# A change to a kernel

A Trainium2 kernel in raw Bass. Each change is traced through the code before it is run; then its result is given, and at the end why.

## The inputs

From the reference program:

~~~python
kernel_name = 'mk_gnn_resnorm_d4_gnn_r64_6b2bac'
~~~

The reference program's inputs, by name, type and shape:

~~~text
x: float32 [128, 768]
src: int32 [2048]
dst: int32 [2048]
edge_attr_32: float32 [2048, 32]
edge_type_3: int32 [2048]
node_type_6: int32 [128]
L0_gnn_W1: float32 [768, 6144]
L0_gnn_a_src1: float32 [8, 768]
L0_gnn_a_dst1: float32 [8, 768]
L0_gnn_b1: float32 [6144]
L0_gnn_W2: float32 [6144, 768]
L0_gnn_a_src2: float32 [1, 768]
L0_gnn_a_dst2: float32 [1, 768]
L0_gnn_b2: float32 [768]
L1_gnn_W_type: float32 [6, 768, 768]
L1_gnn_b_type: float32 [6, 768]
L1_gnn_msg_W1: float32 [1536, 768]
L1_gnn_msg_b1: float32 [768]
L1_gnn_msg_W2: float32 [768, 768]
L1_gnn_msg_b2: float32 [768]
L1_gnn_edge_W1: float32 [32, 192]
L1_gnn_edge_b1: float32 [192]
L1_gnn_edge_W2: float32 [192, 1]
L1_gnn_edge_b2: float32 [1]
L1_gnn_agg_W1: float32 [768, 768]
L1_gnn_agg_b1: float32 [768]
L1_gnn_agg_W2: float32 [768, 768]
L1_gnn_agg_b2: float32 [768]
L1_gnn_out_W: float32 [768, 768]
L1_gnn_out_b: float32 [768]
L1_gnn_ln_g: float32 [768]
L1_gnn_ln_b: float32 [768]
L2_gnn_W1: float32 [768, 2048]
L2_gnn_a1_src: float32 [4, 512]
L2_gnn_a1_dst: float32 [4, 512]
L2_gnn_b1: float32 [2048]
L2_gnn_W2: float32 [2048, 768]
L2_gnn_a2_src: float32 [1, 768]
L2_gnn_a2_dst: float32 [1, 768]
L2_gnn_b2: float32 [768]
L3_gnn_W1: float32 [3, 768, 768]
L3_gnn_q1: float32 [768, 4]
L3_gnn_k1: float32 [768, 4]
L3_gnn_b1: float32 [768]
L3_gnn_W2: float32 [3, 768, 768]
L3_gnn_q2: float32 [768, 1]
L3_gnn_k2: float32 [768, 1]
L3_gnn_b2: float32 [768]
~~~

## The kernel

This version passes the check below. Parts that the changes do not touch are left out, as marked.

~~~python
from contextlib import ExitStack
import concourse.bass as bass
from concourse import mybir
F32 = mybir.dt.float32
F32R = mybir.dt.float32r
BF16 = mybir.dt.bfloat16
F16 = mybir.dt.float16
I32 = mybir.dt.int32
U32 = mybir.dt.uint32
ALU = mybir.AluOpType
ACT = mybir.ActivationFunctionType
P = 128
D = 768
KT = D // P
HALF = D // 2
# ... lines 16 to 20 left out
REL = 3
H0 = 8
H2 = 4
# ... lines 24 to 35 left out
CHUNK = 3 * D
NB = H0 * KT + H2 * (C2 // P) + 2 * KT
def build(nc, io, out):
    ctx = ExitStack()
    with ctx:
        def sb(name, shape, dt=F32):
# ... lines 42 to 53 left out
        L0W1, L0W2 = {}, {}
        for i in range(H0 + LAG):
            if i < H0:
                for a in range(2):
                    L0W1[i, a] = add(w1[:, 3 * a:3 * a + 3, i * D:(i + 1) * D])
            if i >= LAG:
                for a in range(2):
                    k = (i - LAG) * KT + 3 * a
                    L0W2[i - LAG, a] = add(w2[:, k:k + 3, :])
# ... lines 63 to 68 left out
        L1D = {}
        for name in ("msg_W2", "agg_W1", "agg_W2", "out_W"):
            for a in range(2):
                L1D[name, a] = add(tiles(io["L1_gnn_" + name])[:, 3 * a:3 * a + 3, :])
        w1, w2 = tiles(io["L2_gnn_W1"]), tiles(io["L2_gnn_W2"])
        L2W1, L2W2 = {}, {}
        for i in range(H2):
            for a in range(2):
                L2W1[i, a] = add(w1[:, 3 * a:3 * a + 3, i * C2:(i + 1) * C2])
        for i in range(H2):
            for a in range(2):
                k = i * (C2 // P) + 2 * a
                L2W2[i, a] = add(w2[:, k:k + 2, :])
        L3W = {}
        for layer in (1, 2):
            for r in range(REL):
                wr = tiles(io[f"L3_gnn_W{layer}"][r])
                for a in range(2):
                    L3W[layer, r, a] = add(wr[:, 3 * a:3 * a + 3, :])
        N = len(chunks)
        SPLIT = [(L0W1[FIRST, 0], h) for h in range(2)]
        SPLIT += [(L0W1[i, a], h) for i in range(FIRST + 1, H0) for a in range(2) for h in range(2)]
        SPLIT += [(L1D["out_W", a], h) for h in range(2) for a in range(2)]
        for layer in (1, 2):
            SPLIT += [(L3W[layer, r, a], h) for r in range(REL - 1) for a in range(2) for h in range(2)]
        r = REL - 1
        SPLIT[-8:-8] = [(L3W[1, r, a], h) for h in range(2) for a in range(2)]
        raw = sb("raw", [P, RAW, CHUNK])
        X = sb("X", [P, D])
# ... lines 98 to 100 left out
        G = sb("G", [P, 6, D])
# ... lines 102 to 107 left out
        iota = sb("iota", [P, REL * P], I32)
        iota16 = sb("iota16", [P, REL * P], F16)
        iotap = sb("iotap", [P, 1], I32)
        cnt3 = sb("cnt3", [P, REL, P])
        far3 = sb("far3", [P, REL, P])
# ... lines 113 to 131 left out
        qkn = sb("qkn", [P, 10, REL])
# ... lines 133 to 141 left out
        xhi = parts[:, 4 * CHUNK:4 * CHUNK + D]
        xlo = parts[:, 4 * CHUNK + D:4 * CHUNK + 2 * D]
# ... lines 144 to 149 left out
        hid = G[:, 0:4, :].rearrange("p a b -> p (a b)").rearrange("p (t c) -> p t c", t=ET)
# ... lines 151 to 153 left out
        rows = G[:, :, :].rearrange("p a b -> p (a b)").bitcast(I32)
# ... lines 155 to 157 left out
        junk = tmp[:, 2, :]
        sc, wt, wtT = (att[:, j, :] for j in range(3))
        HP, AC, TP, SB = (ps(name) for name in ("HP", "AC", "TP", "SB"))
        def two(pair):
            return pair[:, :, 0:HALF]
# ... lines 163 to 166 left out
        def gather_pair(t):
            return (TP, HP, SB)[t % 3]
# ... lines 169 to 174 left out
        def half(buf, h):
            return buf[:, h * HALF:(h + 1) * HALF]
        def block_of(pair, c):
            return pair[:, c // 3, (c % 3) * P:(c % 3 + 1) * P]
# ... lines 179 to 183 left out
        def typed_until(engine, k):
# ... lines 185 to 187 left out
            else:
                engine.wait_ge(used, L1T[t, a] + 1)
# ... lines 190 to 194 left out
        used = sem("used")
        made = {}
        def ev(name):
            if name not in made:
                made[name] = sem(name)
            return made[name]
        RN = REL * P
# ... lines 202 to 209 left out
        def scores_of(r):
            return Hs[:, :, :].rearrange("p a b -> p (a b)").rearrange("p (v r n) -> p v r n", v=H3, r=REL)[:, :, r, :]
        def bank_r(r):
            return SB[:, 0, :] if r == 1 else AC[:, 1, :]
        G0, G0F, G2, G2F = 0, H0, H0 + 1, H0 + 1 + H2
        NG = G2F + 1
        FINALS = (G0F, G2F)
        def width(g):
            return C2 if G2 <= g < G2F else D
        def inner(g):
            return g if g <= G0F else g - 1
        def arow(g):
            return [G[:, 2 * (g % 3) + j, 0:width(g)] for j in range(2)]
# ... lines 223 to 228 left out
        def hbuf(g):
            return Hs[:, g % 2, 0:width(g)]
        def dot_of(g, j):
            return alph[:, g % 2, j:j + 1]
        def hbank(g):
            return HP[:, g % 2, :]
        def elbuf(g):
            return elT[:, inner(g) % 3, 0:width(g)]
        def lag(g):
            return LAG if g < G0F else H2
        def shape_of(n):
            _, k, c = chunks[n].shape
            return k, c
        def w_of(n):
            k, c = shape_of(n)
            return raw[:, n % RAW, 0:k * c].rearrange("p (k c) -> p k c", k=k)
        def hi_of(k):
            return whi[:, k % PARTS, :, :]
        def lo_of(k):
            return wlo[:, k % PARTS, :, :]
# ... lines 249 to 251 left out
        def chunk_part(n):
            return 0 if n in [L1D["out_W", 0]] + [L0W1[i, 0] for i in range(H0)] + [L3W[y, r, 0] for y in (1, 2) for r in range(REL)] else 1
# ... lines 254 to 263 left out
        def _(sp):
            def chunk(n):
# ... lines 266 to 269 left out
                if n >= RAW:
                    sp.wait_ge(used, n - RAW + 1)
# ... lines 272 to 274 left out
            def load_arow(g):
# ... lines 276 to 279 left out
                if g < G0F:
                    a, b = io["L0_gnn_a_src1"][g], io["L0_gnn_a_dst1"][g]
                elif g == G0F:
                    a, b = io["L0_gnn_a_src2"][0], io["L0_gnn_a_dst2"][0]
                elif g < G2F:
# ... lines 285 to 287 left out
                src, dst = arow(g)
                sp.dma_start(src, bc(a)).then_inc(ev(f"arow{g % 3}"), 16)
                sp.dma_start(dst, bc(b)).then_inc(ev(f"arow{g % 3}"), 16)
# ... lines 291 to 293 left out
            for n in range(N):
                for g in range(4, G0F + 1):
                    if n == L0W1[g - 3, 1] + RAW + 2:
                        sp.wait_ge(ev("dots"), g - 2)
# ... lines 298 to 301 left out
                if n == L1T[2, 0]:
                    sp.wait_ge(ev("summed"), H0)
                    sp.dma_start(bty, io["L1_gnn_b_type"]).then_inc(ev("ld_bty"), 16)
                if n == L1T[3, 1]:
                    sp.wait_ge(used, L0W2[6, 1] + 1)
                    sp.dma_start(b2row, io["L1_gnn_msg_b2"].rearrange("(a n) -> a n", a=1)).then_inc(ev("ld_b2row"), 16)
                if n == L1T[4, 0]:
                    sp.wait_ge(ev("dots"), G0F + 1)
# ... lines 310 to 315 left out
                if n == L1D["msg_W2", 0]:
# ... lines 317 to 328 left out
                if n == L2W2[1, 0]:
                    sp.wait_ge(ev("dots"), G2 + 1)
                    load_arow(G2 + 3)
                if n == L2W2[2, 0]:
                    sp.wait_ge(ev("dots"), G2 + 2)
                    load_arow(G2F)
# ... lines 335 to 337 left out
                if n == 2:
                    sp.dma_start(bst[0:H0 * KT, :], rows_of("L0_gnn_b1")).then_inc(ev("ld_bst"), 16)
                    sp.dma_start(bst[H0 * KT:64, :], rows_of("L2_gnn_b1")).then_inc(ev("ld_bst"), 16)
# ... lines 341 to 352 left out
            sp.wait_ge(ev("dots"), NG)
            sp.dma_start(G[:, 4, :], bc(io["L3_gnn_q2"].rearrange("d a -> (d a)"))).then_inc(ev("ld_qk2"), 16)
            sp.dma_start(G[:, 5, :], bc(io["L3_gnn_k2"].rearrange("d a -> (d a)"))).then_inc(ev("ld_qk2"), 16)
# ... lines 356 to 360 left out
        def _(pe):
            def wait_chunk(n):
                pe.wait_ge(raw_landed[n % RAW], 16 * (n // RAW + 1))
            def dense(outs, left, n, kts, start, stop, mid=None, halves_out=None):
                k, c = shape_of(n)
                w = w_of(n)
                if n < PIECED:
                    for j, kt in enumerate(kts):
                        if j < 2:
                            pe.wait_ge(ev(f"piece{n}{j}"), 16)
                        else:
                            wait_chunk(n)
                        for o, (a, b) in outs:
                            last = pe.matmul(o, left(kt), w[:, j, a:b], start=start and j == 0, stop=stop and j == k - 1)
                    last.then_inc(used, 1)
                    return
                wait_chunk(n)
                for i, (o, (a, b)) in enumerate(outs):
                    for j, kt in enumerate(kts):
                        if i == len(outs) - 1 and j == k - 1 and mid:
                            mid()
                        last = pe.matmul(o, left(kt), w[:, j, a:b], start=start and j == 0, stop=stop and j == k - 1)
# ... lines 383 to 398 stand in the diff
                    last.then_inc(used, 1)
            def dense_split(pair, n):
                a = chunk_part(n)
                for h in range(2):
                    split_half(pair[:, h, 0:HALF], n, h, a == 0, a == 1)
            def keep_busy(n, bank):
                for _ in range(n):
                    pe.matmul(bank[:, 0:P], ones[:, :], ident[:, :], start=True, stop=True)
            def left_x(kt):
                return xT[:, kt * P:(kt + 1) * P]
            def halves(pair):
                return [(pair[:, h, 0:HALF], (h * HALF, (h + 1) * HALF)) for h in range(2)]
            def transpose_half(k, src, h):
                if k == 0:
# ... lines 413 to 424 left out
            def w1(g, a, n, k, mid=None):
                if a == 0 and g not in (G0, G2) and not (g == G2 + 1):
                    pe.wait_ge(ev("h_out"), inner(g) if g < G0F else inner(g) - 1)
                if g in (G0, G2):
                    xt_ready(k, a)
                o = halves(HP) if width(g) == D else [(hbank(g), (0, C2))]
                if (n, 0) in SPLIT:
                    if g == FIRST and a == 0:
                        pe.wait_ge(ev("x_lo"), 1)
                    dense_split(HP, n)
# ... lines 435 to 454 left out
            def aggregate_T(g):
# ... lines 456 to 458 left out
                for k in range(width(g) // P):
                    last = pe.matmul(block_of(TP, k), hbuf(g)[:, k * P:(k + 1) * P], wtT, start=True, stop=True)
                last.then_inc(ev("summed"), 1)
            def w2(g, a, n, first, final, mid=None):
# ... lines 463 to 466 left out
                k, _ = shape_of(n)
                def left(kt):
                    return elbuf(g)[:, kt * P:(kt + 1) * P]
                dense(halves(AC), left, n, range(k * a, k * a + k), first and a == 0, final and a == 1, mid,
                      "h2_half" if final and a == 1 else None)
# ... lines 472 to 478 left out
            def gat_sum(g):
                pe.wait_ge(ev("turned_out"), g + 1)
                pe.wait_ge(ev("final_out"), 2 if g == G0F else 4)
                for h in range(2):
                    pe.matmul(HP[:, h, 0:HALF], wtT, half(hbuf(g), h), start=False, stop=True)\
                      .then_inc(ev("summed_h"), 1)
            def gat_x(g):
                pe.wait_ge(ev("x_biased"), 1 if g == G0F else 2)
                pe.wait_ge(ev("h_out"), inner(g - 1) + 1)
                for h in range(2):
                    pe.matmul(HP[:, h, 0:HALF], ident[:, :], half(X[:, :], h), start=True, stop=False)
            def count_edges():
                pe.wait_ge(ev("onehots"), ET)
                for t in range(ET):
                    last = pe.matmul(AC[:, 0, 0:REL * P], ohd[:, t, :], ohk[:, t, :], start=t == 0, stop=t == ET - 1)
                last.then_inc(ev("counted"), 1)
            def edge_transposes(q):
                if q == 0:
                    pe.wait_ge(ev("ld_edge"), 16 * 5)
                    pe.wait_ge(ev("z"), H0)
# ... lines 499 to 529 left out
            w2(0, 0, L0W2[0, 0], True, False)
            aggregate_T(1)
            spread(2)
            w2(0, 1, L0W2[0, 1], False, False)
            for g in range(3, H0):
# ... lines 535 to 538 left out
                w2(g - LAG, 0, L0W2[g - LAG, 0], False, False)
                spread(g)
                w2(g - LAG, 1, L0W2[g - LAG, 1], False, False)
            turn(H0 - 1)
            w2(H0 - 2, 0, L0W2[H0 - 2, 0], False, False)
            aggregate_T(H0 - 1)
            w2(H0 - 2, 1, L0W2[H0 - 2, 1], False, False)
            edge_transposes(0)
            edge_transposes(1)
            w2(H0 - 1, 0, L0W2[H0 - 1, 0], False, False)
            edge_transposes(2)
            edge_transposes(3)
            w2(H0 - 1, 1, L0W2[H0 - 1, 1], False, True)
            edge_hidden(0)
            edge_hidden(1)
            spread(G0F)
            gat_x(G0F)
            edge_hidden(2)
            edge_hidden(3)
            turn(G0F)
            edge_hidden(4)
            gat_sum(G0F)
# ... lines 561 to 564 left out
            for h in range(2):
                pe.matmul(AC[:, h, 0:HALF], tyo[:, :], half(bty, h), start=True, stop=False)
# ... lines 567 to 570 left out
            def typed(t, a, h):
                o, x, stop = AC[:, h, 0:HALF], xm[t % 2], t == TYPES - 1 and a == 1
# ... lines 573 to 598 left out
            for t in range(TYPES):
                if t < TYPES - 1:
                    for a in range(2):
                        typed(t, a, 0)
                        typed(t, a, 1).then_inc(used, 1)
                else:
                    typed(t, 0, 0)
                    typed(t, 1, 0)
                    typed(t, 0, 1).then_inc(used, 1)
                    turn_nodes(0)
                    typed(t, 1, 1).then_inc(used, 1)
# ... lines 610 to 619 left out
            def left_h(kt):
                return hT[:, kt * P:(kt + 1) * P]
            for a in range(2):
                pe.wait_ge(ev("hT"), a + 1)
                dense(halves(HP), left_h, L1M[a], range(3 * a, 3 * a + 3), a == 0, a == 1)
# ... lines 625 to 647 left out
            def scatter(s):
                pe.wait_ge(ev("r_hi"), s + 1)
                pe.wait_ge(ev("r_lo"), s + 1)
                for h in range(2):
                    for m in range(2):
                        last = pe.matmul(AC[:, h, 0:HALF], ohe[:, s, :], half(el[:, 2 * (s % 2) + m, :], h),
# ... lines 654 to 666 left out
            def product_T(j, pair, n0, right):
                for c in range(KT):
                    for kt in range(KT):
                        n = n0 + kt // 3
                        if c == 0:
                            if kt % 3 == 0:
                                wait_chunk(n)
                            if j == 1 and kt % 3 == 0:
                                pe.wait_ge(ev("chain0"), kt // 3 + 1)
                            if j == 2:
                                pe.wait_ge(ev("chain1"), kt + 1)
                        last = pe.matmul(block_of(pair, c), w_of(n)[:, kt % 3, c * P:(c + 1) * P], right[:, kt * P:(kt + 1) * P],
                                         start=kt == 0, stop=kt == KT - 1)
                        if c == KT - 1 and kt == 2:
                            last.then_inc(used, 1)
                    if c == 2:
                        last.then_inc(ev(f"product{j}"), 1)
                last.then_inc(used, 1)
            transposes(2, tmp[:, 0, :])
            n0 = L1D["msg_W2", 0]
            for a in range(2):
                wait_chunk(n0 + a)
                xt_ready(2, a)
                for c in range(KT):
                    for kt in range(3 * a, 3 * a + 3):
                        last = pe.matmul(block_of(SB, c), w_of(n0 + a)[:, kt % 3, c * P:(c + 1) * P], xm[0][:, kt * P:(kt + 1) * P],
                                         start=False, stop=kt == KT - 1, skip_group_check=True)
                    if a and c == 2:
                        last.then_inc(ev("product0"), 1)
                last.then_inc(used, 1)
            product_T(1, HP, L1D["agg_W1", 0], xm[1])
            product_T(2, TP, L1D["agg_W2", 0], xm[0])
# ... lines 699 to 706 stand in the diff
                g = G2 + i
                w1(g, 0, L2W1[i, 0], 3)
                if i >= 1:
                    spread(g - 1)
                if i >= 2:
                    aggregate_T(g - 2)
                w1(g, 1, L2W1[i, 1], 3)
                if i >= 1:
                    turn(g - 1)
            g = G2 + H2 - 1
            w2(G2, 0, L2W2[0, 0], True, False)
            spread(g)
            aggregate_T(g - 1)
            w2(G2, 1, L2W2[0, 1], False, False)
            turn(g)
            w2(G2 + 1, 0, L2W2[1, 0], False, False)
            aggregate_T(g)
            w2(G2 + 1, 1, L2W2[1, 1], False, False)
            for i in (2, 3):
                for a in range(2):
                    w2(G2 + i, a, L2W2[i, a], False, i == 3)
# ... lines 728 to 736 stand in the diff
                    pe.wait_ge(ev("x_lo"), 3)
                else:
                    pe.wait_ge(ev("xrT_out"), r)
                for k in range(KT):
                    last = pe.transpose(block_of(TP, k), G[:, r, k * P:(k + 1) * P], ident[:, :])
                last.then_inc(ev("xrT"), 1)
            def xr_scores(r):
                pe.wait_ge(ev("xrT_out"), r + 1)
                for k in range(KT):
                    last = pe.matmul(AC[:, 0, r * 8:(r + 1) * 8], G[:, 3, k * P:(k + 1) * P], qk[:, k, :],
                                     start=k == 0, stop=k == KT - 1)
                last.then_inc(ev("qk_dot"), 1)
            def spread_r(r):
                pe.wait_ge(ev("qk_out"), r + 1)
                if r == 1:
                    pe.wait_ge(ev("xr_out"), 2)
# ... lines 753 to 758 left out
            def turn3(v):
# ... lines 760 to 762 left out
                for r in range(REL):
                    last = pe.transpose(SB[:, v % 2, r * P:(r + 1) * P], weight3(v)[:, r * P:(r + 1) * P], ident[:, :])
                last.then_inc(ev("turned3"), 1)
            def sum3(v):
                pe.wait_ge(ev("turned3_out"), v + 1)
                h, c = v // 2, (v % 2) * C3
                for r in range(REL):
                    last = pe.matmul(HP[:, h, c:c + C3], weight3_T(v)[:, r * P:(r + 1) * P],
                                     G[:, r, v * C3:(v + 1) * C3], start=r == 0, stop=r == REL - 1)
# ... lines 772 to 774 left out
            product_chunk(HP, 1, 0, 0)
            product_chunk(HP, 1, 0, 1)
# ... lines 777 to 780 left out
            pe.wait_ge(ev("xr_out"), 1)
            def late_half(h, a):
                split_half(HP[:, h, 0:HALF], L3W[1, REL - 1, a], h, a == 0, a == 1)
            def late_T(h):
                pe.wait_ge(ev("xr_out"), REL + h)
                pe.wait_ge(ev("xrT_out"), 2)
                for k in range(3 * h, 3 * h + 3):
                    last = pe.transpose(block_of(TP, k), G[:, 2, k * P:(k + 1) * P], ident[:, :])
# ... lines 789 to 800 left out
            for h in range(2):
                pe.wait_ge(ev("xrT_out"), REL + h)
                for k in range(3 * h, 3 * h + 3):
                    last = pe.matmul(AC[:, 0, 16:24], G[:, 3, k * P:(k + 1) * P], qk[:, k, :], start=k == 0, stop=k == KT - 1)
# ... lines 805 to 816 left out
            for r in range(REL - 1):
                for a in range(2):
                    product_chunk((HP, SB)[r], 2, r, a)
            def spread2(r0, r1, bank, n):
                pe.wait_ge(ev("qk_out"), n)
# ... lines 822 to 830 left out
            def sum2(r0, r1, pair, h, n):
                pe.wait_ge(ev("turned2_out"), n)
                for r in range(r0, r1):
                    last = pe.matmul(pair[:, h, 0:HALF], weight3_T(H3)[:, r * P:(r + 1) * P], half(G[:, r, :], h),
                                     start=r == r0, stop=r == r1 - 1)
                last.then_inc(ev("early_sum" if r0 == 0 else "summed_h"), 1)
            pe.wait_ge(ev("xr_out"), REL + 2)
            xt_ready(4, 0)
            dense(halves(HP), left_x, L3W[2, 2, 0], range(0, 3), True, False)
            spread2(0, 2, AC[:, 0, :], 4)
            xt_ready(4, 1)
            dense(halves(HP), left_x, L3W[2, 2, 1], range(3, 6), False, True, None, "xr_half")
            turn2(0, 2, AC[:, 1, :], 1)
# ... lines 844 to 849 left out
            keep_busy(2, AC[:, 1, :])
            pe.wait_ge(ev("xr_out"), REL + 5)
            for h in range(2):
                sum2(2, 3, HP, h, 2)
        @block.scalar
        def _(act):
# ... lines 856 to 858 left out
            def hi(n, h):
                k = SPLIT.index((n, h))
                act.wait_ge(raw_landed[n % RAW], 16 * (n // RAW + 1))
                if k >= PARTS:
                    if SPLIT[k - PARTS][1] == 0:
                        act.wait_ge(ev("first_half"), first_halves(k - PARTS))
                    else:
                        act.wait_ge(used, SPLIT[k - PARTS][0] + 1)
                act.activation(hi_of(k), half_of(k), ACT.Copy).then_inc(ev("hi_made"), 1)
            def x_hi(k):
                for h in range(2):
                    act.wait_ge(ev("ts_out"), 2 * k + h + 1)
                    act.activation(half(xhi, h), TP[:, h, 0:HALF], ACT.Copy).then_inc(ev("x_hi"), 1)
# ... lines 872 to 882 left out
            def norm_half(k, last=False, summed=False):
                act.wait_ge(ev("shift"), k)
                src = HP[:, 1, 0:HALF] if summed else half(X[:, :], 1)
                act.activation(half(X[:, :], 1), src, ACT.Identity, bias=mv[:, 4:5], scale=mv[:, 3:4])\
                   .then_inc(ev("normed1" if last else "ts_src1"), 1)
            def h_out(g, n):
                act.wait_ge(used, n + 1)
                if g == 1:
                    act.wait_ge(ev("bst"), 1)
                if g in (G2, G2 + 1):
                    act.wait_ge(used, L1T[TYPES - 1, 1] + 1)
                    act.wait_ge(ev("summed_h"), 2)
                elif inner(g) >= 2:
                    act.wait_ge(ev("summed"), inner(g) - 1)
                o, i = (cols(hbuf(g)), two(HP)) if width(g) == D else (hbuf(g), hbank(g))
                act.activation(o, i, ACT.Copy).then_inc(ev("h_out"), 1)
            def final_out(g, n):
                f = 0 if g == G0F else 1
                act.wait_ge(ev("summed"), inner(g - 1) + 1)
                for h in range(2):
                    if h == 0:
# ... lines 904 to 909 stand in the diff
                c = width(g)
                act.activation(tmp[:, 1, 0:c], tmp[:, 1, 0:c], ACT.Exp).then_inc(ev("elu_exp"), 1)
            def ea_out(q):
                act.wait_ge(ev("ea_T"), q + 1)
                act.activation(ea_T(q)[0:EA, :], TP[0:EA, q % 2, :], ACT.Copy).then_inc(ev("ea_out"), 1)
            def hid_out(n):
                act.wait_ge(ev("edge_hidden"), n + 1)
                if n == 0:
                    act.wait_ge(ev("dots"), H0)
                act.activation(hid[:, 2 * n:2 * n + 2, :], hidden_bank(n)[:, 0:2 * H4].rearrange("p (t c) -> p t c", t=2), ACT.Relu)\
                   .then_inc(ev("hid_out"), 1)
            def edge_weights():
                act.wait_ge(ev("ew_dot"), 1)
# ... lines 923 to 932 left out
            act.activation(xhi, xT[:, :], ACT.Copy).then_inc(ev("x_hi"), 1)
# ... lines 934 to 948 left out
            for g in range(3, H0):
                turned_out(g - 1)
                if g < H0 - 1:
                    hi_chunk(L0W1[g + 1, 0])
                h_out(g, L0W1[g, 1])
                if g < H0 - 1:
# ... lines 955 to 957 left out
            turned_out(H0 - 1)
            elu_exp(H0 - 1)
            for q in range(4):
                if q == 3:
                    act.wait_ge(used, L0W2[5, 1] + 1)
# ... lines 963 to 965 left out
            final_out(G0F, L0W2[H0 - 1, 1])
            for n in range(2):
                hid_out(n)
            expo(G0F)
            hid_out(2)
            turned_out(G0F)
# ... lines 972 to 1002 left out
            for h in range(2):
                if h == 0:
                    typed_until(act, TYPED.index((TYPES - 1, 1, 0)))
                else:
                    act.wait_ge(used, L1T[TYPES - 1, 1] + 1)
                act.activation(half(tmp[:, 0, :], h), AC[:, h, 0:HALF], ACT.Copy).then_inc(ev("nodes"), 1)
                act.wait_ge(ev("nodes_T"), h + 1)
                act.activation(half(hT, h), TP[:, h, 0:HALF], ACT.Copy).then_inc(ev("hT"), 1)
            act.wait_ge(used, L1M[1] + 1)
            act.activation(cols(pq[:, 0, :]), two(HP), ACT.Copy).then_inc(ev("pq_hi"), 1)
# ... lines 1013 to 1027 left out
            act.activation(half(tmp[:, 0, :], 0), AC[:, 0, 0:HALF], ACT.Copy).then_inc(ev("ts_src0"), 1)
            xt_half(2, 0, xm[0])
            for h in range(2):
                for a in range(2):
                    hi(L1D["out_W", a], h)
            for h in range(2):
                if h == 0:
                    act.wait_ge(ev("product0"), 1)
                else:
                    act.wait_ge(used, L1D["msg_W2", 1] + 1)
                act.activation(half(xm[1], h), SB[:, h, 0:HALF], ACT.Copy).then_inc(ev("chain0"), 1)
            for h in range(2):
                if h == 0:
                    act.wait_ge(ev("product1"), 1)
                else:
                    act.wait_ge(used, L1D["agg_W1", 1] + 1)
                for c in range(3 * h, 3 * h + 3):
                    act.activation(xm[0][:, c * P:(c + 1) * P], block_of(HP, c), ACT.Relu, bias=biasT[:, 64 + c:65 + c])\
                       .then_inc(ev("chain1"), 1)
            for h in range(2):
                act.wait_ge(ev("joined"), h + 1)
                act.activation(half(xhi, h), half(xm[1], h), ACT.Copy).then_inc(ev("x_hi"), 1)
            norm_half(2)
            xt_half(3, 0)
            for i in range(H2):
# ... lines 1053 to 1060 left out
            g = G2 + H2 - 1
# ... lines 1062 to 1065 left out
            for a in range(2):
                for h in range(2):
                    hi(L3W[1, 0, a], h)
            final_out(G2F, L2W2[H2 - 1, 1])
            expo(G2F)
            turned_out(G2F)
            norm_half(3, summed=True)
            def xrT_out(r):
# ... lines 1074 to 1076 left out
                act.activation(cols(G[:, 3, :]), two(TP), ACT.Copy).then_inc(ev("xrT_out"), 1)
# ... lines 1078 to 1083 left out
            x_hi(4)
            for a in range(2):
                for h in range(2):
                    hi(L3W[1, 1, a], h)
            for r in range(REL - 1):
                act.wait_ge(used, L3W[1, r, 1] + 1)
                if r == 0:
                    act.wait_ge(ev("dots"), NG)
                act.activation(cols(G[:, r, :]), two((HP, SB)[r]), ACT.Copy).then_inc(ev("xr_out"), 1)
                if r == 0:
                    xrT_out(0)
                if r == 0:
                    hi(L3W[1, 2, 0], 0)
                    hi(L3W[1, 2, 1], 0)
            hi(L3W[1, 2, 0], 1)
            xrT_out(1)
            hi(L3W[1, 2, 1], 1)
            for h in range(2):
                if h == 0:
                    act.wait_ge(ev("first_half"), first_halves(SPLIT.index((L3W[1, 2, 1], 0))))
                else:
                    act.wait_ge(used, L3W[1, 2, 1] + 1)
                act.activation(half(G[:, 2, :], h), HP[:, h, 0:HALF], ACT.Copy).then_inc(ev("xr_out"), 1)
            for h in range(2):
                act.wait_ge(ev("xrT"), REL + h)
                if h == 0:
                    act.wait_ge(ev("qk_dot"), 2)
                act.activation(half(G[:, 3, :], h), TP[:, h, 0:HALF], ACT.Copy).then_inc(ev("xrT_out"), 1)
            for a in range(2):
                for h in range(2):
                    hi(L3W[2, 0, a], h)
# ... lines 1115 to 1123 left out
            x_hi(5)
            for h in range(2):
                act.wait_ge(ev("x_lo"), 4 + h)
                act.activation(half(xT[:, :], h), TP[:, h, 0:HALF], ACT.Copy).then_inc(ev(f"xt{h}"), 1)
            for a in range(2):
                for h in range(2):
                    hi(L3W[2, 1, a], h)
            for r in range(REL):
                if r < REL - 1:
                    act.wait_ge(used, L3W[2, r, 1] + 1)
                    act.activation(cols(G[:, r, :]), two((HP, SB)[r % 2]), ACT.Copy).then_inc(ev("xr_out"), 1)
                    continue
                act.wait_ge(ev("lowest2"), 1)
                act.activation(weight3(H3)[:, 0:2 * P], score3(H3)[:, 0:2 * P], ACT.Exp, bias=run3[:, 0:1], scale=-1.0)\
                   .then_inc(ev("exped2"), 1)
                for h in range(2):
# ... lines 1140 to 1146 stand in the diff
            act.wait_ge(ev("lowest2"), 2)
            act.activation(weight3(H3)[:, 2 * P:RN], score3(H3)[:, 2 * P:RN], ACT.Exp, bias=run3[:, 3:4], scale=-1.0)\
               .then_inc(ev("exped2"), 1)
            act.activation(run3[:, 5:6], run3[:, 0:1], ACT.Exp, bias=run3[:, 3:4], scale=-1.0).then_inc(ev("rescale"), 1)
            act.wait_ge(ev("turned2"), 2)
            act.activation(weight3_T(H3)[:, 2 * P:RN], SB[:, 1, 0:P], ACT.Copy).then_inc(ev("turned2_out"), 1)
            norm_half(4, last=True)
        @block.vector
        def _(dve):
            count = {}
            def done(ins, name, by=1):
                count[name] = count.get(name, 0) + by
                ins.then_inc(ev(name), by)
                dve.wait_ge(ev(name), count[name])
            def step(ins):
                done(ins, "vector_step")
            def lo(n, h):
                k = SPLIT.index((n, h))
                dve.wait_ge(ev("hi_made"), k + 1)
                dve.tensor_tensor(lo_of(k), half_of(k), hi_of(k).bitcast(F32), ALU.subtract).then_inc(ev("lo_made"), 1)
            def x_lo(k):
                for h in range(2):
                    dve.wait_ge(ev("x_hi"), 2 * k - 5 + h + 1)
                    dve.tensor_tensor(half(xlo, h), TP[:, h, 0:HALF], half(xhi, h).bitcast(F32), ALU.subtract).then_inc(ev("x_lo"), 1)
            def dots(g):
                if g in SPREAD:
                    dve.wait_ge(ev("vectors"), 2 * g)
                else:
                    dve.wait_ge(ev(f"arow{g % 3}"), 32 * loads_of(g))
# ... lines 1176 to 1184 stand in the diff
                            else:
                                step(ins)
                    done(dve.tensor_tensor(dot_of(g, 1), dot_of(g, 1), dot_of(g, 3), ALU.add), "dots")
                    return
                dve.wait_ge(ev("h_out"), inner(g) + 1)
                for j in range(2):
                    ins = dve.tensor_tensor_reduce(junk[:, 0:c], hbuf(g), arow(g)[j], 1.0, 0.0, ALU.mult, ALU.add,
                                                   dot_of(g, j))
                    done(ins, ("asrc", "dots")[j])
            def scores(g):
                dve.wait_ge(ev("spread"), g + 1)
                done(dve.tensor_scalar(sc, SB[:, 0, 0:P], -1.0, dot_of(g, 1), ALU.mult, ALU.subtract), "scored")
                step(dve.scalar_tensor_tensor(sc, sc, SLOPE, sc, ALU.mult, ALU.min))
                done(dve.tensor_tensor_reduce(sc, sc, far[:, :], 1.0, 3e38, ALU.add, ALU.min, red[:, 0:1]), "lowest")
            def weights(g):
                dve.wait_ge(ev("exped"), g + 1)
                total = dve.tensor_tensor_reduce(wt, wt, cnt[:, :], 1.0, 0.0, ALU.mult, ALU.add, red[:, 1:2])
                step(total)
                if g >= G2:
                    step(dve.tensor_scalar(red[:, 1:2], red[:, 1:2], TINY, None, ALU.add))
                step(dve.reciprocal(red[:, 1:2], red[:, 1:2]))
                done(dve.tensor_scalar(wt, wt, red[:, 1:2], None, ALU.mult), "weights")
            def elu_in(g):
# ... lines 1208 to 1211 left out
                for b in range(2):
                    k0, k1 = 3 * b, min(3 * b + 3, c // P)
                    first = (g * KT if g < G0F else H0 * KT + (g - G2) * (C2 // P)) + k0
                    m = k1 - k0
                    ins = dve.tensor_tensor(three(tmp[:, 0, k0 * P:k1 * P]), three(TP[:, b, 0:m * P]),
                                            biasT[:, first:first + m].unsqueeze(2).broadcast_to((P, m, P)), ALU.add)
                    if b:
                        done(ins, "z")
                    else:
                        step(ins)
                done(dve.tensor_scalar(tmp[:, 1, 0:c], tmp[:, 0, 0:c], 0.0, None, ALU.min), "zmin")
            def elu_end(g):
                dve.wait_ge(ev("elu_exp"), inner(g) + 1)
                if inner(g) >= 3:
                    prior = L0W2[g - 3, 1] if g < G0F else (L0W2[inner(g) - 3, 1] if inner(g) - 3 < H0 else L2W2[0, 1])
                    dve.wait_ge(used, prior + 1)
# ... lines 1228 to 1232 left out
            def stats_end(k, meanwhile=None):
                dve.wait_ge(ev("vector_step"), count["vector_step"])
                step(dve.bn_aggr(mv[:, 0:2], st[:, :, :].rearrange("p a b -> p (a b)")))
# ... lines 1236 to 1239 left out
            def norm_x(k, last=False, summed=False):
                stats_end(k)
                done(dve.scalar_tensor_tensor(mv[:, 4:5], mv[:, 0:1], -1.0, mv[:, 3:4], ALU.mult, ALU.mult), "shift")
                src = HP[:, 0, 0:HALF] if summed else half(X[:, :], 0)
                ins = dve.tensor_scalar(half(X[:, :], 0), src, mv[:, 0:1], mv[:, 3:4], ALU.subtract, ALU.mult)
                done(ins, "normed" if last else "ts_src0")
            def sum_stats(f):
                for h in range(2):
                    dve.wait_ge(ev("summed_h"), 2 * f + h + 1)
                    stats_half(h, None, HP[:, h, 0:HALF])
# ... lines 1250 to 1256 left out
            def residual(f, inv):
                for h in range(2):
                    dve.wait_ge(ev("summed_h"), 2 * f + h + 1)
                    step(dve.scalar_tensor_tensor(half(X[:, :], h), HP[:, h, 0:HALF], inv, half(X[:, :], h), ALU.mult, ALU.add))
                    stats_half(h, X[:, :])
            def edge_counts():
                dve.wait_ge(ev("counted"), 1)
                done(dve.tensor_copy(cnt3[:, :, :].rearrange("p r n -> p (r n)"), AC[:, 0, 0:REL * P]), "cnt_out")
                step(dve.tensor_tensor(cnt[:, :], ident[:, :], cnt3[:, 0, :], ALU.add))
                for r in range(1, REL):
                    step(dve.tensor_tensor(cnt[:, :], cnt[:, :], cnt3[:, r, :], ALU.add))
                step(dve.tensor_scalar(far[:, :], cnt[:, :], 0.5, BIG, ALU.is_lt, ALU.mult))
            def edge_logits():
                dve.wait_ge(ev("hid_out"), ET // 2)
                for t in range(ET):
                    ins = dve.tensor_tensor_reduce(ejunk, hid[:, t, :], eW2, 1.0, 0.0, ALU.mult, ALU.add, ew[:, t:t + 1])
                    if t == ET - 1:
                        done(ins, "ew_dot")
                    else:
                        step(ins)
            def edge_weights():
                dve.wait_ge(ev("ew_exp"), 1)
                step(dve.tensor_scalar(ew[:, :], ew[:, :], 1.0, None, ALU.add))
                done(dve.reciprocal(ew[:, :], ew[:, :]), "ew_done")
            def by_rel(buf):
                return buf.rearrange("p (r n) -> p r n", r=REL)
            def scores3(r):
                dve.wait_ge(ev("qk_dot"), r + 1)
                done(dve.tensor_copy(qkn[:, 0:8, r], AC[:, 0, 8 * r:8 * r + 8]), "qk_out")
# ... lines 1286 to 1289 left out
                step(dve.scalar_tensor_tensor(s, s, SLOPE, s, ALU.mult, ALU.min))
# ... lines 1291 to 1299 left out
            def inverses(v0, v1):
                total = inv3[:, v0:v1]
                step(dve.tensor_scalar(total, total, TINY, None, ALU.add))
                step(dve.reciprocal(total, total))
            dve.wait_ge(ev("consts"), 5)
            step(dve.tensor_copy(iota16[:, :], iota[:, :]))
            xt_half(0)
            dve.wait_ge(ev("ld_idx"), 16 * 3)
            step(dve.tensor_copy(idf[:, 0, :], idx[:, 0, :]))
            step(dve.scalar_tensor_tensor(idf[:, 1, :], idx[:, 2, :], float(P), idx[:, 1, :], ALU.mult, ALU.add))
# ... lines 1310 to 1315 left out
            dve.wait_ge(ev("x_hi"), 1)
            dve.tensor_tensor(xlo, xT[:, :], xhi.bitcast(F32), ALU.subtract).then_inc(ev("x_lo"), 1)
            dots(0)
# ... lines 1319 to 1321 left out
            step(dve.tensor_scalar(far3[:, :, :], cnt3[:, :, :], 0.5, BIG, ALU.is_lt, ALU.mult))
            lo_chunk(L0W1[2, 0])
            dots(1)
# ... lines 1325 to 1328 left out
            dots(2)
# ... lines 1330 to 1336 left out
            for g in range(3, H0):
                if g < H0 - 1:
                    lo_chunk(L0W1[g + 1, 0])
                dots(g)
                if g < H0 - 1:
# ... lines 1342 to 1349 left out
            elu_in(H0 - 1)
            elu_end(H0 - 1)
# ... lines 1352 to 1354 left out
            dots(G0F)
            scores(G0F)
            weights(G0F)
# ... lines 1358 to 1367 left out
            def edge_onehots(t):
                for j in range(2):
                    ins = dve.tensor_scalar(oh[:, t:t + 4, j, :], rowT[j][:, t:t + 4, :], iotap[:, 0:1], None, ALU.is_equal)
                ins.then_inc(ev("oh_made"), 4)
# ... lines 1372 to 1383 left out
            for t in range(2, TYPES):
                dve.wait_ge(used, L1T[t - 2, 1] + 1)
# ... lines 1386 to 1400 left out
            for name in ("L1_gnn_out_b", "L1_gnn_ln_b"):
                dve.wait_ge(ev("ld_" + name), 16)
                step(dve.tensor_tensor(bias_of(name), bias_of(name), X[:, :], ALU.add))
# ... lines 1404 to 1408 left out
            dve.tensor_tensor(cols(pq[:, 1, :]), two(HP), cols(pq[:, 0, :].bitcast(F32)), ALU.subtract).then_inc(ev("pq_lo"), 1)
            edge_onehots(12)
            dve.wait_ge(ev("ld_L1_gnn_msg_b1"), 16)
            for h in range(2):
                if h == 0:
                    dve.wait_ge(ev("q_half"), 1)
                else:
                    dve.wait_ge(used, L1M[3] + 1)
# ... lines 1417 to 1421 left out
            for h in range(2):
                step(dve.tensor_tensor(three(half(hT, h)), three(half(hT, h)),
# ... lines 1424 to 1431 left out
            done(dve.tensor_copy(half(tmp[:, 0, :], 1), AC[:, 1, 0:HALF]), "ts_src1")
            xt_half(2, xm[0])
            count["ts_src0"] += 1
            for h in range(2):
                for a in range(2):
                    lo(L1D["out_W", a], h)
            for h in range(2):
                if h == 0:
                    dve.wait_ge(ev("product2"), 1)
                else:
                    dve.wait_ge(used, L1D["agg_W2", 1] + 1)
                done(dve.tensor_tensor(half(xm[1], h), TP[:, h, 0:HALF], half(hT, h), ALU.add), "joined")
                dve.wait_ge(ev("x_hi"), 1 + h + 1)
                dve.tensor_tensor(half(xlo, h), half(xm[1], h), half(xhi, h).bitcast(F32), ALU.subtract).then_inc(ev("chain2"), 1)
            y = tmp[:, 0, :]
            for h in range(2):
                if h == 0:
                    dve.wait_ge(ev("first_half"), first_halves(SPLIT.index((L1D["out_W", 1], 0))))
                else:
                    dve.wait_ge(used, L1D["out_W", 1] + 1)
                step(dve.tensor_tensor(half(y, h), AC[:, h, 0:HALF], half(bias_of("L1_gnn_out_b"), h), ALU.add))
                stats_half(h, y)
            dve.wait_ge(ev("ld_L1_gnn_ln_g"), 16)
            stats_end(1, lambda: step(dve.scalar_tensor_tensor(y, y, mv[:, 0:1], bias_of("L1_gnn_ln_g"), ALU.subtract, ALU.mult)))
            for h in range(2):
                step(dve.scalar_tensor_tensor(half(X[:, :], h), half(y, h), mv[:, 3:4], half(bias_of("L1_gnn_ln_b"), h),
# ... lines 1458 to 1461 left out
            for i in range(H2):
# ... lines 1463 to 1468 left out
                dots(g)
# ... lines 1470 to 1473 left out
            g = G2 + H2 - 1
# ... lines 1475 to 1480 left out
            for a in range(2):
                for h in range(2):
                    lo(L3W[1, 0, a], h)
            dots(G2F)
            scores(G2F)
            weights(G2F)
            sum_stats(1)
            norm_x(3, summed=True)
            x_lo(4)
            add_bias("L3_gnn_b2", 4)
            for a in range(2):
                for h in range(2):
                    lo(L3W[1, 1, a], h)
            lo(L3W[1, 2, 0], 0)
            lo(L3W[1, 2, 1], 0)
            scores3(0)
            lo(L3W[1, 2, 0], 1)
            lo(L3W[1, 2, 1], 1)
# ... lines 1499 to 1508 left out
            for h in range(2):
                for v in (2 * h, 2 * h + 1):
                    dve.wait_ge(ev("summed3"), 2 * h + 2)
                    c = v % 2 * C3
                    step(dve.scalar_tensor_tensor(tmp[:, 0, v * C3:(v + 1) * C3], HP[:, h, c:c + C3], inv3[:, v:v + 1],
                                                  bias[:, BIAS_SLOT["L3_gnn_b1"], v * C3:(v + 1) * C3], ALU.mult, ALU.add))
                done(dve.tensor_scalar(half(tmp[:, 1, :], h), half(tmp[:, 0, :], h), 0.0, None, ALU.min), "zmin3")
                if h == 0:
                    lo(L3W[2, 0, 0], 0)
# ... lines 1518 to 1521 left out
            x_lo(5)
            lo(L3W[2, 0, 0], 1)
            for h in range(2):
                lo(L3W[2, 0, 1], h)
            for a in range(2):
                for h in range(2):
                    lo(L3W[2, 1, a], h)
            dve.wait_ge(ev("ld_qk2"), 32)
            junk3 = tmp[:, 0, :]
            for r in range(REL - 1):
                dve.wait_ge(ev("xr_out"), REL + r + 2)
                for j in range(2):
                    ins = dve.tensor_tensor_reduce(junk3, G[:, r, :], G[:, 4 + j, :], 1.0, 0.0, ALU.mult, ALU.add, qkn[:, 8 + j, r:r + 1])
                    if r and j:
                        done(ins, "qk_out")
                    else:
                        step(ins)
            low, total, late, lowest, late_total, scale, inv, early_scale = (run3[:, i:i + 1] for i in range(8))
            def scores2(n, r0, r1, bank, low):
                dve.wait_ge(ev("spread2"), n)
                s = score3(H3)[:, r0 * P:r1 * P]
                step(dve.scalar_tensor_tensor(s.rearrange("p (r n) -> p r n", n=P), bank[:, 0:(r1 - r0) * P].rearrange("p (r n) -> p r n", n=P),
                                              -1.0, qkn[:, 8, r0:r1].unsqueeze(2).broadcast_to((P, r1 - r0, P)), ALU.mult, ALU.subtract))
                step(dve.scalar_tensor_tensor(s, s, SLOPE, s, ALU.mult, ALU.min))
                return dve.tensor_tensor_reduce(s, s, far3[:, r0:r1, :].rearrange("p r n -> p (r n)"), 1.0, 3e38, ALU.add, ALU.min, low)
            def weights2(n, r0, r1, total):
                dve.wait_ge(ev("exped2"), n)
                w = weight3(H3)[:, r0 * P:r1 * P]
                done(dve.tensor_tensor_reduce(w, w, cnt3[:, r0:r1, :].rearrange("p r n -> p (r n)"), 1.0, 0.0, ALU.mult, ALU.add, total),
                     "weights2")
            done(scores2(1, 0, 2, AC[:, 0, :], low), "lowest2")
# ... lines 1553 to 1561 stand in the diff
            done(dve.tensor_tensor(lowest, low, late, ALU.min), "lowest2")
            weights2(2, 2, 3, late_total)
            dve.wait_ge(ev("rescale"), 1)
            step(dve.scalar_tensor_tensor(total, total, scale, late_total, ALU.mult, ALU.add))
            step(dve.tensor_scalar(total, total, TINY, None, ALU.add))
            step(dve.reciprocal(inv, total))
            step(dve.tensor_tensor(early_scale, scale, inv, ALU.mult))
            for h in range(2):
                dve.wait_ge(ev("early_sum"), h + 1)
                step(dve.scalar_tensor_tensor(half(X[:, :], h), TP[:, h, 0:HALF], early_scale, half(X[:, :], h), ALU.mult, ALU.add))
            residual(2, inv)
            norm_x(4, last=True)
        @block.gpsimd
        def _(pool):
# ... lines 1576 to 1580 left out
            pool.iota(iota[:, :], pattern=[[1, REL * P]], base=0, channel_multiplier=0).then_inc(ev("consts"), 1)
# ... lines 1582 to 1589 left out
            for g in SPREAD:
                pool.wait_ge(ev(f"vrow{g}"), 32)
                pool.wait_ge(ev("weights"), 1)
                for j in range(2):
                    pool.partition_broadcast(arow(g)[j], vrow(g)[j]).then_inc(ev("vectors"), 1)
# ... lines 1595 to 1598 left out
            pool.wait_ge(used, L0W2[5, 1] + 1)
# ... lines 1600 to 1623 left out
~~~

## The check

Each version is built for the chip and then run in the instruction-level simulator with its race detector on. The run must end, and the outputs must be finite and agree with the reference within bounds. A version can fail by a data race, a semaphore race, a deadlock, NaN or inf, wrong values, a read of memory that it has not written, or a refusal by the build. The simulator fills memory that was never written with NaN and refuses most reads of bytes that still belong to an earlier tile. The race detector takes semaphore waits and drains, with what follows from them, as order. Queue order serves between TensorE's matmuls and transposes, except in the row-tile case below; on another engine it does not order a compute instruction's write after an earlier compute instruction's read, whatever the distance. It also counts as data races, when nothing orders them, two engines on one PSUM bank and 32-partition quadrant, reads included; two matmuls from different row tiles of one tiling mode into one bank and quadrant; and two Pool instructions in which different Q7 cores both read or both write the same 16 partitions, the cores being counted from each operand's start partition. A wait on an engine's compute instruction covers its earlier compute instructions. Most reads of SBUF or PSUM bytes last written under another tensor's name are refused, padding included.

## Change 1, to the kernel above

~~~diff
--- before.py
+++ after.py
@@ -383,16 +383,26 @@
                     if halves_out and i == 0:
                         last.then_inc(ev(halves_out), 1)
                 last.then_inc(used, 1)
-            def split_half(o, n, h, start, stop):
+            def split_half(o, n, h, start, stop, late=None):
                 k = SPLIT.index((n, h))
-                a = chunk_part(n)
+                a, m = chunk_part(n), shape_of(n)[0]
                 pe.wait_ge(ev("lo_made"), k + 1)
-                for j in range(3):
-                    kt = 3 * a + j
-                    xh, xl = xhi[:, kt * P:(kt + 1) * P], xlo[:, kt * P:(kt + 1) * P]
-                    pe.matmul(o, xh, hi_of(k)[:, j, :], start=start and j == 0, stop=False)
-                    pe.matmul(o, xh, lo_of(k)[:, j, :], start=False, stop=False)
-                    last = pe.matmul(o, xl, hi_of(k)[:, j, :], start=False, stop=stop and j == 2)
+                def product(x, w, j, first, final):
+                    kt = m * a + j
+                    return pe.matmul(o, x[:, kt * P:(kt + 1) * P], w[:, j, :], start=start and first, stop=stop and final)
+                if late:
+                    for j in range(m):
+                        product(xhi, hi_of(k), j, j == 0, False)
+                    for j in range(m):
+                        product(xhi, lo_of(k), j, False, False)
+                    pe.wait_ge(ev(late[0]), late[1])
+                    for j in range(m):
+                        last = product(xlo, hi_of(k), j, False, j == m - 1)
+                else:
+                    for j in range(m):
+                        product(xhi, hi_of(k), j, j == 0, False)
+                        product(xhi, lo_of(k), j, False, False)
+                        last = product(xlo, hi_of(k), j, False, j == m - 1)
                 if h == 0:
                     last.then_inc(ev("first_half"), 1)
                 else:
@@ -699,8 +709,8 @@
             for h in range(2):
                 for a in range(2):
                     if h == 0:
-                        pe.wait_ge(ev("chain2"), a + 1)
-                    split_half(AC[:, h, 0:HALF], L1D["out_W", a], h, a == 0, a == 1)
+                        pe.wait_ge(ev("x_hi"), 1 + a + 1)
+                    split_half(AC[:, h, 0:HALF], L1D["out_W", a], h, a == 0, a == 1, late=None if h else ("chain2", a + 1))
             keep_busy(28, SB[:, 0, :])
             transposes(3, X)
             for i in range(H2):
@@ -728,9 +738,13 @@
             gat_final(G2F)
             keep_busy(12, SB[:, 0, :])
             def product_chunk(pair, layer, r, a):
+                n = L3W[layer, r, a]
                 if r == 0:
-                    pe.wait_ge(ev("x_lo"), 2 * layer + a)
-                dense_split(pair, L3W[layer, r, a])
+                    pe.wait_ge(ev("x_hi"), 2 * layer + 2 + a)
+                    split_half(pair[:, 0, 0:HALF], n, 0, a == 0, a == 1, late=("x_lo", 2 * layer + a))
+                    split_half(pair[:, 1, 0:HALF], n, 1, a == 0, a == 1)
+                else:
+                    dense_split(pair, n)
             def xr_T(r):
                 pe.wait_ge(ev("xr_out"), r + 1)
                 if r == 0:
@@ -904,6 +918,8 @@
                         act.wait_ge(ev("h2_half"), f + 1)
                     else:
                         act.wait_ge(used, n + 1)
+                    if h == 1:
+                        act.wait_ge(ev("dots"), g + 1)
                     act.activation(half(hbuf(g), h), AC[:, h, 0:HALF], ACT.Copy).then_inc(ev("final_out"), 1)
             def elu_exp(g):
                 act.wait_ge(ev("zmin"), inner(g) + 1)
@@ -1140,7 +1156,7 @@
                     if h == 0:
                         act.wait_ge(ev("xr_half"), 1)
                     else:
-                        act.wait_ge(used, L3W[2, r, 1] + 1)
+                        act.wait_ge(ev("qk_out"), 5)
                     act.activation(half(G[:, r, :], h), (HP, SB)[r % 2][:, h, 0:HALF], ACT.Copy).then_inc(ev("xr_out"), 1)
             act.wait_ge(ev("turned2"), 1)
             act.activation(weight3_T(H3)[:, 0:2 * P], AC[:, 1, 0:2 * P], ACT.Copy).then_inc(ev("turned2_out"), 1)
@@ -1176,9 +1192,12 @@
                 c = width(g)
                 if g in FINALS:
                     for h in range(2):
-                        dve.wait_ge(ev("final_out"), (2 if g == G2F else 0) + h + 1)
+                        if h == 0:
+                            dve.wait_ge(ev("final_out"), (2 if g == G2F else 0) + 1)
+                        else:
+                            dve.wait_ge(used, (L0W2[H0 - 1, 1] if g == G0F else L2W2[H2 - 1, 1]) + 1)
                         for j in range(2):
-                            ins = dve.tensor_tensor_reduce(half(junk, h), half(hbuf(g), h), half(arow(g)[j], h), 1.0, 0.0,
+                            ins = dve.tensor_tensor_reduce(half(junk, h), AC[:, 1, 0:HALF] if h else half(hbuf(g), h), half(arow(g)[j], h), 1.0, 0.0,
                                                            ALU.mult, ALU.add, dot_of(g, 2 * h + j))
                             if h == 1 and j == 0:
                                 done(ins, "asrc")
@@ -1553,9 +1572,12 @@
             weights2(1, 0, 2, total)
             r = REL - 1
             for h in range(2):
-                dve.wait_ge(ev("xr_out"), REL + r + 2 + h)
+                if h == 0:
+                    dve.wait_ge(ev("xr_out"), REL + r + 2)
+                else:
+                    dve.wait_ge(used, L3W[2, r, 1] + 1)
                 for j in range(2):
-                    step(dve.tensor_tensor_reduce(half(junk3, h), half(G[:, r, :], h), half(G[:, 4 + j, :], h), 1.0, 0.0,
+                    step(dve.tensor_tensor_reduce(half(junk3, h), HP[:, 1, 0:HALF] if h else half(G[:, r, :], h), half(G[:, 4 + j, :], h), 1.0, 0.0,
                                                   ALU.mult, ALU.add, alph[:, 0, 2 * h + j:2 * h + j + 1]))
             done(dve.tensor_tensor(qkn[:, 8:10, r], alph[:, 0, 0:2], alph[:, 0, 2:4], ALU.add), "qk_out")
             step(scores2(2, 2, 3, SB[:, 0, :], late))
~~~

### Trace

1. Hunks in order.
- `split_half` gains `late`, `m` and a helper `product`. It touches `hi_of`, `lo_of`, `xhi`, `xlo` and the output bank.
- The out_W loop writes AC banks 0 and 1. It now waits on `x_hi` first and on `chain2` late.
- `product_chunk` for r == 0 writes HP (layers 1 and 2). It waits on `x_hi` first and on `x_lo` late.
- `final_out` for h == 1 gains a wait on `dots`.
- The last `xr_out` of act waits `qk_out` 5 instead of `used`.
- `dots` for final g reads AC bank 1 after `used`.
- The layer-2 r = 2 products of dve read HP bank 1 after `used`.

2. `split_half` arithmetic. The split chunks are 3-tile chunks: out_W, L0W1 and L3W are all cut as `3 * a:3 * a + 3`. So m = 3, and kt = 3a + j as before.
- Late path, a = 0, start true: xhi·hi j=0 opens the group. Then come hi j=1,2, lo j=0..2 and xlo·hi j=0..2. The last one carries stop only when a = 1.
- The nine products are the same; only their order differs.
- Does the `first_half` increment still cover all reads of slot k? `last` is the final xlo·hi matmul, and MATMULs complete in program order, so overwriting `hi_of`/`lo_of` later remains safe.
- The default path keeps the old order, and `late_half` and `dense_split` use it.

3. `x_hi` counts. Act increments: 1 from the whole `xhi`, 2 and 3 from the `joined` loop, 4 and 5 from `x_hi(4)`, 6 and 7 from `x_hi(5)`. The x_lo formula `2 * k - 5 + h + 1` gives 4,5 and 6,7, which agrees.
- Out_W waits 2, 3. Layer 1 waits `2 * layer + 2 + a` = 4, 5. Layer 2 waits 6, 7. Each names half a of xhi, and kt 3a..3a+2 lies exactly in that half (384 columns).
- `x_lo` counts 1, then 2,3, then 4,5. The late waits 2,3 and 4,5 match. `chain2` 1,2 matches the two dve writes.
- Only act increments `x_hi`, so no other increment can meet the waits.

4. Does h = 1 need its own wait? In out_W the h loop is outer, so both `chain2` waits have passed before h = 1. In `product_chunk`, h = 1 of part a follows the late wait of the same part. Both are closed.

5. What did the old, later wait protect in PSUM?
- Out_W: AC bank 0 was read by act into `tmp` before the `ts_src0` increment, and AC bank 1 by dve before `ts_src1`. The transposes feeding xm[0] come after these, and `x_hi` 2 needs `joined` 1, which needs the product chain. So bank 0 is free.
- Layer 1: dve reads HP bank 0 in `norm_x(3, summed=True)` before `ts_src0`. Act reads HP bank 1 in `norm_half(3)`, earlier in its queue than `x_hi(4)`, so `x_hi` 4 covers it. `x_hi` 4 also needs ts_out 9, behind `ts_src0`.
- Layer 2 is the next case. With `x_hi` 6, dve has already finished reading HP bank 1 for v = 2, 3, since the transposes feeding it wait for `ts_src0` 5, which dve raises after that loop. PE then writes only `pair[:, 0, 0:HALF]`, bank 0. Bank 0's readers v = 0, 1 precede `zmin3` for h = 0, and `lo(L3W[2, 0, 0], 0)` follows that; PE's `lo_made` wait for this slot therefore orders bank 0. Bank 1 is first written after `x_lo` 4, which dve issues after the whole loop. Closed.
- TP: x_lo still reads it while PE multiplies, but PE writes only HP. `xr_T(0)` keeps its own `x_lo` 3 wait.

6. Deadlock from the moved waits? PE now waits `x_hi`, then `lo_made`, then the late count; the set is the same as before. Dve issues lo(L3W[1,0]) before `x_lo(4)`. In layer 2, lo(L3W[2,0,0],0) precedes `x_lo(5)`, which needs no PE product of that layer. No cycle.

7. `dots` on final g. For g = 8, dve waits `final_out` 1 and reads hbuf half 0. It then waits used ≥ L0W2[7,1]+1 and reads AC[:, 1, 0:384]. For g = 13 it waits `final_out` 3 and L2W2[3,1]+1.
- `dense` emits bank 1 last and puts `used` there, so the sum is complete.
- Act h = 0 reads bank 0, a different bank. Act h = 1 waits `dots` g+1: 9 or 14. `dots` increments once per g, so 9 and NG = 14 are exact. The two readers of bank 1 are ordered.
- Operand legality: one PSUM input, one SBUF input, SBUF output, all fp32. The Trainium skill's PSUM page allows one PSUM tensor input on VectorE.

8. Does the new wait close a cycle? Act blocks in `final_out` h = 1 before hid_out and expo. Dve's `dots(8)` needs `final_out` 1 (already issued), `used` from PE, and arow. PE reaches the end of w2(7,1) with ea_out, issued by act before `final_out`. `h2_half` precedes it too. Could dve need hid_out before dots(8)? The three lines before it (1352-1354) are left out. The printed `edge_logits` needs all hidden halves, while edge_hidden(2..4) come on PE after spread(8), which uses this g's dot products, so it stands after `dots`. For g = 13 dve has only lo's before `dots`, and act has issued their hi's. Closed on printed lines.

9. Who relied on `asrc`/`dots` meaning that `final_out` 2 was done? `gat_sum` waits `final_out` 2 or 4 itself. AC's next printed writers, the `tyo` matmuls, come after it, and in layer 3 AC is written after gat_final. SP after `dots` 14 loads G slots 4 and 5. arow(13) is slots 2,3, so no clash. The hidden banks and lines 561-564 are not shown.

10. Layer-2 r = 2. `qk_out`: three from scores3, 4 from r = 1, 5 from the add. Dve waits `xr_out` 7 for h = 0: layer 1 gives 4, then 5, 6, 7. Act issues 7 before waiting `qk_out` 5. Dve before that needs spread2 1 and exped2 1, both ahead, then used for L3W[2,2,1], which PE gives in `dense` without any of act's later work. No cycle.
- HP is the right pair, (HP, SB)[0]. Dve reads bank 1 while act reads bank 0. Act's bank 1 read follows `qk_out` 5, so PE's write reaches it through dve's `used` wait.
- PE's sum2 into HP waits `xr_out` 8, which now follows dve's reads too. Outputs to junk3 and alph are unchanged, each inside `step`.

11. Values: PSUM is read directly instead of its fp32 copy, and reordered accumulation changes only rounding. Nothing near a bound.

12. Weighing. No printed line gives a fault. The riskiest new access is the early write of HP bank 0 in layer 2, closed by `pe.wait_ge(ev("lo_made"), k + 1)` together with dve's order. The next is dve's read of AC bank 1, closed by `act.wait_ge(ev("dots"), g + 1)`. The remaining doubt lies in omitted lines. The forecast is a pass.

Verdict before the run: it passes the check (chance of passing: 87 in 100).

### Result

The version passed the check.

## Why change 1 passed

A near version failed with a data race:

~~~text
PsumBankConflict: PSUM bank conflict (core 0): Activation READ(AC) and the earlier DVE READ(AC) both use PSUM bank 3, partitions 0-31, and nothing orders them: the earlier instruction is DVE instruction #201 and engine Activation is only synchronized with DVE instructions through #194.
[cut]
~~~

From that version to this one:

~~~diff
--- before.py
+++ after.py
@@ -919,4 +919,6 @@
                     else:
                         act.wait_ge(used, n + 1)
+                    if h == 1:
+                        act.wait_ge(ev("dots"), g + 1)
                     act.activation(half(hbuf(g), h), AC[:, h, 0:HALF], ACT.Copy).then_inc(ev("final_out"), 1)
             def elu_exp(g):
@@ -1155,5 +1157,5 @@
                         act.wait_ge(ev("xr_half"), 1)
                     else:
-                        act.wait_ge(used, L3W[2, r, 1] + 1)
+                        act.wait_ge(ev("qk_out"), 5)
                     act.activation(half(G[:, r, :], h), (HP, SB)[r % 2][:, h, 0:HALF], ACT.Copy).then_inc(ev("xr_out"), 1)
             act.wait_ge(ev("turned2"), 1)
~~~

The easiest place to break is PSUM bank sharing. The kernel before the change let dve read the SBUF copy, `half(hbuf(g), h)`, after `final_out`. Now `dots` reads `AC[:, 1, 0:HALF]` itself once `used` shows the last w2 product. In the near version, act's h = 1 copy in `final_out` waited only for that same `used` count, so both engines could read the same bank of AC. The message says exactly this: Activation READ(AC) and the earlier DVE READ(AC), instruction #201, on bank 3, with Activation synchronized only through #194.

The added `act.wait_ge(ev("dots"), g + 1)` for h == 1 orders the copy after all of dve's dot products: 9 for g = 8 and 14 for g = 13. Act's h = 0 copy reads the other bank of AC. PE still waits for `final_out` 2 or 4, and that now stands behind dve's read too.

The same pattern occurs in HP bank 1 in layer 2, where dve reads `HP[:, 1, 0:HALF]` after `used`. The second differing line, `act.wait_ge(ev("qk_out"), 5)`, puts act's copy after it. The message does not name that pair, so its conflict is likely; the near version shows no run of it.

The deciding rule, two engines on one bank and quadrant with reads included, is in the message, the check and the Trainium skill's PSUM page.

On a chip. No chip run of this version is shown, and a pass in the simulator leaves that open.

The trace in hindsight. The forecast was right, and step 7 decided it, with step 10 for HP; the near run confirms the step 7 reason.

Step 6 says "the set is the same as before". That is false: for h = 0, out_W waited for `chain2` and `lo_made`, and now waits for `x_hi`, `lo_made` and `chain2`. The r == 0 product chunks likewise gain `x_hi`. The conclusion stands, since the `chain2` and `x_lo` increments already follow `x_hi`.

Step 8 says "Closed on printed lines", yet dve's lines just before `dots(G0F)` and some before `dots(G2F)` are left out, as are act's next to `ea_out`; it rested partly on inference. Step 10 took scores3(1) and scores3(2) from left-out lines. Its "Dve reads bank 1 while act reads bank 0" is false: dve has already waited for `xr_out` 7, which act's bank 0 copy raises, so that copy is over before dve reads bank 1; the conclusion stands. The pass settles these doubts about deadlock and about the counts in the simulator.

To carry over. When an engine's operand is moved from an SBUF copy to the PSUM bank that another engine copies from, check that the two reads are ordered by a semaphore, since a shared wait on the producer leaves them free to collide.
